# A change to a kernel

A Trainium2 kernel in raw Bass. Each change is traced through the code before it is run; then its result is given, and at the end why.

## The inputs

The reference program's inputs, by name, type and shape:

~~~text
x: float32 [32, 256, 256]
condB_t: float32 [32]
itok_B_34_63: int32 [32]
fside_Bx16xSxS_0: float32 [32, 16, 256, 256]
condB_dt: float32 [32]
condB_gatescore: float32 [32]
mask_Bx1xSxS_bk0: bool [32, 1, 256, 256]
L0_cond_W1: float32 [128, 512]
L0_cond_b1: float32 [512]
L0_cond_W2: float32 [512, 512]
L0_cond_b2: float32 [512]
L0_cond_Wsc: float32 [512, 256]
L0_cond_bsc: float32 [256]
L0_cond_Wsh: float32 [512, 256]
L0_cond_bsh: float32 [256]
L0_cond_gamma: float32 [256, 256]
L0_cond_beta: float32 [256, 256]
L0_cond_W_in: float32 [256, 256]
L0_cond_b_in: float32 [256]
L0_cond_W_out: float32 [256, 256]
L0_cond_b_out: float32 [256]
L1_cond_W_ada: float32 [256, 512]
L1_cond_b_ada: float32 [512]
L1_cond_Wq: float32 [256, 256]
L1_cond_bq: float32 [256]
L1_cond_Wk: float32 [256, 256]
L1_cond_bk: float32 [256]
L1_cond_Wv: float32 [256, 256]
L1_cond_bv: float32 [256]
L1_cond_Wo: float32 [256, 256]
L1_cond_bo: float32 [256]
L1_cond_W1: float32 [256, 1024]
L1_cond_b1: float32 [1024]
L1_cond_W2: float32 [1024, 256]
L1_cond_b2: float32 [256]
L1_cond_g2: float32 [256]
L1_cond_beta2: float32 [256]
L2_cond_A_grid: float32 [2, 256, 256]
L2_cond_B_grid: float32 [3, 256, 256]
L3_cond_Wq: float32 [256, 256]
L3_cond_bq: float32 [256]
L3_cond_Wk: float32 [256, 256]
L3_cond_bk: float32 [256]
L3_cond_Wv: float32 [256, 256]
L3_cond_bv: float32 [256]
L3_cond_Wo: float32 [256, 256]
L3_cond_bo: float32 [256]
L3_cond_W1: float32 [256, 1024]
L3_cond_b1: float32 [1024]
L3_cond_W2: float32 [1024, 256]
L3_cond_b2: float32 [256]
L3_cond_gamma1: float32 [256]
L3_cond_beta1: float32 [256]
L3_cond_gamma2: float32 [256]
L3_cond_beta2: float32 [256]
~~~

## The kernel

This version passes the check below. Parts that the changes do not touch are left out, as marked.

~~~python
import math
from contextlib import ExitStack
import numpy as np
import concourse.bass as bass
from concourse import mybir
F32 = mybir.dt.float32
F32R = mybir.dt.float32r
BF16 = mybir.dt.bfloat16
FP16 = mybir.dt.float16
U8 = mybir.dt.uint8
I32 = mybir.dt.int32
ALU = mybir.AluOpType
ACT = mybir.ActivationFunctionType
AX = mybir.AxisListType
NEG = -1.0e30
EPS = 1e-5
COLS = {}
_n = 0
for _name, _k in (("b_in", 2), ("bq1", 2), ("bk1", 2), ("bf1", 8), ("bq3", 2), ("bk3", 2), ("bf3", 8),
                  ("g2", 2), ("beta2", 2), ("ga1", 2), ("be1", 2), ("ga2", 2), ("be2", 2),
                  ("c1", 4), ("c2", 4), ("csc", 2), ("csh", 2), ("ada", 4),
                  ("fr0", 1), ("ph0", 1), ("pi0", 1), ("fr1", 1)):
    COLS[_name] = (_n, _n + _k)
    _n += _k
NCOL = _n
ROWS = {n: i for i, n in enumerate(("b_out", "bv1", "bo1", "b21", "bv3", "bo3", "b23"))}
SQUARE = {n: 8192 + 512 * i for i, n in enumerate(("W_in", "W_out", "o1", "o3", "q1", "k1", "v1", "q3", "k3", "v3"))}
class Engine:
    def __init__(self, eng, new_sem, name, cost, delay):
        self.eng, self.new_sem, self.name, self.cost, self.delay = eng, new_sem, name, cost, delay
        self.table = None
        self.seen = {}
        self.sem, self.count, self.n_sems = None, 0, 0
        self.at = 0.0
    def wait(self, tokens):
        for sem, value, _ in tokens:
            if self.seen.get(sem.name, 0) < value:
                self.seen[sem.name] = value
                self.eng.wait_ge(sem, value)
    def when(self, tokens, cost):
        self.at = max([self.at, *(x[2] for x in tokens)]) + cost
        return self.at
    def __call__(self, tokens, fn, cost=None, table=None):
        self.wait(tokens)
        cost = self.cost if cost is None else cost
        if table not in (None, self.table):
            self.table, cost = table, cost + 1.28
        if self.sem is None or self.count >= 4000:
            self.sem, self.count = self.new_sem(f"s_{self.name}{self.n_sems}"), 0
            self.n_sems += 1
        self.count += 1
        fn(self.eng).then_inc(self.sem, 1)
        return (self.sem, self.count, self.when(tokens, cost) + self.delay)
    def go(self, tokens, fn, cost=None, table=None):
        yield max([0.0, *(x[2] for x in tokens)]), self
        return self(tokens, fn, cost, table)
    def send(self, tokens, slot, out, in_, more=False, lag=2.3):
        yield max([0.0, *(x[2] for x in tokens)]), self
        return self.dma(tokens, slot, out, in_, more, lag)
    def dma(self, tokens, slot, out, in_, more=False, lag=2.3):
        self.wait(tokens if more else [*tokens, (slot[0], slot[1], 0.0)])
        slot[1] += 16
        self.eng.dma_start(out, in_).then_inc(slot[0], 16)
        return (slot[0], slot[1], self.when(tokens, self.cost) + lag)
class Buf:
    def __init__(self, t):
        self.t, self.free = t, []
class Ring:
    def __init__(self, tensors):
        self.bufs = [Buf(t) for t in tensors]
    def get(self):
        while not self.bufs:
            yield None
        return self.bufs.pop(0)
    def put(self, buf, tokens):
        buf.free = list(tokens)
        self.bufs.append(buf)
class Shared(Ring):
    def __init__(self, tensors, most):
        super().__init__(tensors)
        self.most, self.oldest, self.held, self.owner = most, 0, {}, {}
    def get(self, b):
        while not self.bufs or b != self.oldest and len(self.bufs) - 1 < self.most - self.held.get(self.oldest, 0):
            yield None
        buf = self.bufs.pop(0)
        self.held[b] = self.held.get(b, 0) + 1
        assert self.held[b] <= self.most
        self.owner[id(buf)] = b
        return buf
    def put(self, buf, tokens):
        self.held[self.owner[id(buf)]] -= 1
        super().put(buf, tokens)
def build(nc, A, OUT, scr, NB=32, NS=6):
    ctx = ExitStack()
    with ctx:
        def sb(name, shape, dt=F32):
            return ctx.enter_context(nc.sbuf_tensor(name, shape, dt))
        def sem(name):
            return ctx.enter_context(nc.semaphore(name))
        def slot(name):
            return [sem(name), 0]
        PE, DV, AC, PL, SP = (Engine(e, sem, n, c, s) for e, n, c, s in (
# ... lines 103 to 109 left out
        er, eg = sb("er", [128, 16]), sb("eg", [128, 16])
        Gm = sb("Gm", [128, 1024])
        rows = sb("rows", [128, len(ROWS) * 256])
        cols = sb("cols", [128, NCOL])
# ... lines 114 to 117 left out
        MU = [sb(f"MU{i}", [128, 512], U8) for i in range(2)]
        MN = sb("MN", [128, 512], BF16)
        BT = [sb(f"BT{i}", [128, 1024]) for i in range(3)]
        Qs = [sb(f"Qs{i}", [128, 512], F32R) for i in range(2)]
        Ks = [sb(f"Ks{i}", [128, 1024], F32R) for i in range(2)]
        U = Shared([sb(f"U{i}", [128, 512]) for i in range(34)], 8)
        SM = Ring([sb(f"SM{i}", [128, 16]) for i in range(8)])
        PB = Ring([sb(f"PB{i}", [128, 512]) for i in range(4)])
        PH = Ring([sb(f"PH{i}", [128, 512], FP16) for i in range(4)])
        PO = Ring([sb(f"PO{i}", [128, 512], FP16) for i in range(4)])
        VP = Ring([sb(f"VP{i}", [128, 2 * 16 * 52], BF16) for i in range(3)])
        mx = [sb(f"mx{i}", [128, 64]) for i in range(2)]
        RD = Ring([sb(f"RD{i}", [128, 128]) for i in range(2)])
        bank = [ctx.enter_context(nc.psum_tensor(f"bank{i}", [128, 512], F32)) for i in range(8)]
        LB, SB_, TB, VB = Ring(bank[0:3]), Ring(bank[3:5]), Ring(bank[5:7]), Ring(bank[7:8])
# ... lines 133 to 142 left out
        def col(name, i=0):
            a = COLS[name][0] + i
            return cols[:, a:a + 1]
        def row(name):
            return rows[:, ROWS[name] * 256:ROWS[name] * 256 + 256]
        def row2(name):
            return row(name).unsqueeze(1).broadcast_to([128, 2, 256])
        def v2(t):
            return t[:, :].rearrange("p (a n) -> p a n", a=2)
        def f32(t):
            return t[:, :].bitcast(F32)
        def wide(v):
            return v.unsqueeze(1).broadcast_to([128, 2, 256])
        t_id0 = PL([], lambda e: e.memset(ident[:, :], 0.0))
        t_c0 = PL([], lambda e: e.memset(caus[:, :], 0.0))
        t_id = PL([t_id0], lambda e: e.affine_select(out=ident[:, :], in_=ident[:, :], compare_op=ALU.not_equal,
                                                     fill=1.0, base=0, pattern=[[-1, 128]], channel_multiplier=1))
        t_caus = PL([t_c0], lambda e: e.affine_select(out=caus[:, 128:256], in_=caus[:, 128:256],
                                                      compare_op=ALU.is_ge, fill=NEG, base=0,
                                                      pattern=[[-1, 128]], channel_multiplier=1))
# ... lines 163 to 178 left out
        def run(g):
            try:
                while True:
                    next(g)
            except StopIteration as e:
                return e.value
        def embed(xc, t_in, freq, phase, phase2, out, n):
# ... lines 186 to 190 left out
            t = DV([t] + sm[2].free, lambda e: e.tensor_scalar(y, e0, 1 / (2 * math.pi), phase, ALU.mult, ALU.add))
            t = DV([t] + sm[1].free, lambda e: e.tensor_scalar(k, y, 12582912.0, 12582912.0, ALU.add, ALU.subtract))
            for c in (c1, c2, c3):
                t = DV([t], lambda e, c=c: e.scalar_tensor_tensor(out=e0, in0=k, scalar=-c, in1=e0,
# ... lines 195 to 201 left out
        def half_silu(z, t_z, out):
            h = run(U.get(0))
            n = z.shape[-1]
            t = AC([t_z] + h.free, lambda e: e.activation(h.t[:, 0:n], z, ACT.Tanh))
            t = DV([t], lambda e: e.scalar_tensor_tensor(out=out, in0=h.t[:, 0:n], scalar=1.0, in1=z,
                                                         op0=ALU.add, op1=ALU.mult))
            U.put(h, [t])
            return t
# ... lines 210 to 214 left out
        t_tv = SP.dma([], d_cst[1], tv[:, 0, :], A["t"].unsqueeze(0).broadcast_to([128, 32]))
        t_ti = SP.dma([], d_cst[1], ti[:, :], A["itok"].unsqueeze(0).broadcast_to([128, 32]), True)
        for g, (a, z) in enumerate(((0, 5), (5, 9), (9, 11))):
            for i in range(a, z):
# ... lines 219 to 221 left out
        SP.dma([], d_cst[3], gT[:, :], A["gT"])
        t_gb = SP.dma([], d_cst[3], bT[:, :], A["bT"], True)
        n_w = Wf.shape[1]
        t_wf = SP.dma([], d_w[0], Wf[:, 8192:n_w], A["wf"][:, 8192:n_w])
# ... lines 226 to 231 left out
        t = DV([t], lambda e: e.tensor_scalar(tv[:, 3, :], tv[:, 2, :], 0.01, None, ALU.mult))
        t = DV([t], lambda e: e.tensor_scalar(tv[:, 4, :], tv[:, 3, :], 1024.0, 1024.0, ALU.add, ALU.subtract))
        t = DV([t], lambda e: e.tensor_tensor(tv[:, 5, :], tv[:, 3, :], tv[:, 4, :], ALU.subtract))
        t = DV([t], lambda e: e.scalar_tensor_tensor(out=tv[:, 6, :], in0=tv[:, 4, :], scalar=-100.0, in1=tv[:, 2, :],
                                                     op0=ALU.mult, op1=ALU.add))
# ... lines 237 to 243 left out
        def small_lin(waits, n_out, n_k, weight, rhs, evac):
            b = run(LB.get())
            for m in range(n_out):
                def mm(e, m=m):
                    for k in range(n_k):
                        last = e.matmul(b.t[:, m * 32:m * 32 + 32], weight(k, m), rhs(k),
                                        start=(k == 0), stop=(k == n_k - 1))
                    return last
                t = PE(waits + b.free, mm)
            t = evac(b.t, t)
            LB.put(b, [t])
            return t
        def evac_half(name, n, dst, plus):
            def go(ps, t):
                for m in range(n):
                    t2 = DV([t, t_cols], lambda e, m=m: e.tensor_scalar(dst[:, m, :], ps[:, m * 32:m * 32 + 32],
                                                                        col(name, m), plus, ALU.add, ALU.mult))
                return t2
            return go
# ... lines 263 to 279 left out
        b_ = run(LB.get())
        def mm(e):
            for k in range(2):
                last = e.matmul(b_.t[0:32, :], hc[:, 8 + k, :], CWA[k].t[:, :],
                                start=(k == 0), stop=(k == 1))
            return last
        t_cond = PE([t, t_cw[2]] + b_.free, mm)
        t = DV([t_cond, t_ab0], lambda e: e.tensor_tensor(adar[:, :], b_.t[0:32, :], adab[:, :], ALU.add))
        LB.put(b_, [t])
# ... lines 289 to 296 left out
        def load_x():
            for b in range(NB):
                while b > state["started"] + 1:
                    yield None
                xt = yield from U.get(b)
                t = yield from SP.send(xt.free, d_x[b % 2], xt.t[:, :], A["xT"][b])
                t_x[b] = (xt, t)
        def edges(t, base):
            v = t[:, :].rearrange("p (a n) -> p a n", a=2)
            return [v[:, :, 252 * i:252 * i + 4] for i in range(2)]
        def e4(t, i):
            return t.rearrange("p (a i j) -> p a i j", a=2, i=2)[:, :, i, :]
        def several(b, n):
            got = []
            for _ in range(n):
                got.append((yield from U.get(b)))
            return got
        late = {}
        def load_rest():
            late["w1"] = yield from SP.send([], d_w[5], Wf[:, 0:4096], A["wf"][:, 0:4096])
            t_G = yield from SP.send([], d_w[1], Gm[:, :], A["G"])
            yield from SP.send([], d_cst[5], cA0[:, :], A["A"][0])
            yield from SP.send([], d_cst[5], cB0[:, :], A["B"][0], True)
            s = yield from several(-1, 4)
            a1, b1, b2, ce = (x.t for x in s)
            w = [x for y in s for x in y.free]
            yield from SP.send(w, d_cst[5], a1[:, :], A["A"][1], True)
            yield from SP.send(w, d_cst[5], b1[:, :], A["B"][1], True)
            yield from SP.send(w, d_cst[5], b2[:, :], A["B"][2], True)
            t = yield from SP.send(w, d_cst[5], ce[:, 0:48], A["edge"], True)
            t_cf = yield from DV.go([t], lambda e: e.tensor_tensor(cP[:, :], b1[:, :], a1[:, :], ALU.subtract))
            t_cf = yield from DV.go([t_cf], lambda e: e.tensor_scalar(cP[:, :], cP[:, :], 0.5, None, ALU.mult))
            t_cf = yield from DV.go([t], lambda e: e.tensor_tensor(cM[:, :], b1[:, :], a1[:, :], ALU.add))
# ... lines 330 to 340 left out
            late["w3"] = yield from SP.send([], d_w[0], Wf[:, 4096:8192], A["wf"][:, 4096:8192])
            late["stencil"] = t_G, t_cf
        def lin_T(name, X, waits):
            b = yield from LB.get()
            a = SQUARE[name]
            def mm(e):
                for m in range(2):
                    for k in range(2):
                        w = Wf[:, a + k * 256 + m * 128:a + k * 256 + m * 128 + 128]
                        last = e.matmul(b.t[:, m * 256:m * 256 + 256], w, X.t[:, k * 256:k * 256 + 256],
                                        start=(k == 0), stop=(k == 1))
                return last
            return b, (yield from PE.go(waits + [t_wf] + b.free, mm, 1.8))
        def lin_N(name, X, waits):
            b = yield from LB.get()
            a = SQUARE[name]
            def mm(e):
                for m in range(2):
                    for k in range(2):
                        x = X.t[:, k * 256 + m * 128:k * 256 + m * 128 + 128]
                        last = e.matmul(b.t[:, m * 256:m * 256 + 256], x, Wf[:, a + k * 256:a + k * 256 + 256],
                                        start=(k == 0), stop=(k == 1))
                return last
            return b, (yield from PE.go(waits + [t_wf] + b.free, mm, 1.8))
        def split(u, t_u, h):
            hi, lo = (x.t[:, :].bitcast(F32R) for x in (h, u))
            t = yield from AC.go([t_u] + h.free, lambda e: e.activation(hi, u.t[:, :], ACT.Copy))
            return (yield from PL.go([t], lambda e: e.tensor_tensor(lo, u.t[:, :], h.t[:, :], ALU.subtract)))
        def turn(x, t_x):
            b = yield from LB.get()
            def mm(e):
                for d in range(2):
                    for s in range(2):
                        last = e.transpose(b.t[:, d * 256 + s * 128:d * 256 + s * 128 + 128],
                                           x[:, s * 256 + d * 128:s * 256 + d * 128 + 128], ident[:, :])
                return last
            return b, (yield from PE.go([t_x, t_id] + b.free, mm, 0.48))
        def rstd(v, out, t_v):
            t = yield from PL.go([t_v], lambda e: e.tensor_scalar(out, v, EPS, 1.0, ALU.add, ALU.mult), 0.15)
            return (yield from PL.go([t, t_mh], lambda e: e.tensor_tensor(out, out, mh[:, 0:out.shape[-1]], ALU.pow), 0.57))
        def norm_tokens(x, t_x, out, w_out):
            m = yield from SM.get()
# ... lines 383 to 388 left out
            for s in range(2):
                t3 = yield from DV.go([t] + w_out, lambda e, s=s: e.tensor_scalar(
                    out[:, s * 256:s * 256 + 256], x[:, s * 256:s * 256 + 256], mv[:, 2 * s:2 * s + 1],
                    st[:, s:s + 1], ALU.subtract, ALU.mult), 0.32)
            SM.put(m, [t3])
            return t3
        def norm_all(x, t_x, b, release):
# ... lines 396 to 403 left out
            k = yield from LB.get()
            t = yield from PE.go([t, t_ones] + k.free, lambda e: e.matmul(k.t[:, 0:2], ones[:, :], mv, start=True, stop=True), 0.15)
            t = yield from DV.go([t], lambda e: e.tensor_copy(g, k.t[:, 0:2]), 0.15)
            LB.put(k, [t])
            t = yield from DV.go([t], lambda e: e.scalar_tensor_tensor(out=v, in0=g[:, 0:1], scalar=g[:, 0:1], in1=g[:, 1:2],
                                                         op0=ALU.mult, op1=ALU.subtract), 0.1)
            t = yield from DV.go([t], lambda e: e.tensor_scalar(v, v, -1.0, None, ALU.mult), 0.1)
            t_rs = yield from rstd(v, rs, t)
            t = yield from DV.go([t, t_gb] + u.free, lambda e: e.scalar_tensor_tensor(
                out=u.t[:, :], in0=x[:, :], scalar=g[:, 0:1], in1=gT[:, :], op0=ALU.subtract, op1=ALU.mult))
            release(t)
            t = yield from DV.go([t, t_rs], lambda e: e.scalar_tensor_tensor(
# ... lines 416 to 427 left out
        def add(rank, generator):
            live.append([rank, None, generator])
# ... lines 430 to 446 left out
        def mask_biases():
            last = []
            for n in range(8 * NB):
                while n not in loaded:
# ... lines 451 to 454 left out
                if n % 8 == 0:
                    t_mn = yield from PL.go([t_m, *last], lambda e: e.tensor_scalar(MN[:, :], MU[m][:, :], NEG, None, ALU.mult),
                                            1.9)
                    state["mu"][m] = [t_mn]
                t = yield from PL.go([t_b, t_mn], lambda e: e.tensor_tensor(
                    bt, bt, MN[:, :].unsqueeze(1).broadcast_to([128, 2, 512]), ALU.add), 2.1)
                state["bt"][n], last = t, [t]
        def heads(x, b, ctx_, V, Qt, Kt, waits):
            causal = x == 3
# ... lines 464 to 467 left out
            mxt, mx_i = mx[number % 2], number % 2
            t_q, t_k, t_v = waits
            stacks = {}
            pairs = [(j, et) for j in range(4) for et in range(2)]
            def stack():
                for j in range(4):
# ... lines 474 to 482 left out
                    for c, src in enumerate((Kt[0], Kt[0], Kt[1])):
                        for h in range(2):
                            p, s = 32 * c + 16 * h, 32 * j + 16 * h
                            t = yield from SP.send(w, d_st[i], q3(f32(Ks[i]))[p:p + 16, :, 256 * h:256 * h + 256],
                                       q3(src.t[:, :])[s:s + 16, :, :], True)
                    stacks[j] = (t, i)
                for r in (*Qt, *Kt):
# ... lines 490 to 494 left out
            def until(ready):
                while not ready():
                    yield None
            def score(n):
# ... lines 499 to 502 left out
                for q in range(2):
                    sbk = yield from SB_.get()
                    w = 128 if causal and q == 0 else 256
                    def mm(e):
                        o = sbk.t[:, 0:2 * w].rearrange("p (h k) -> p h k", h=2)
                        return e.matmul(o, Qs[i][0:96, et * 256 + q * 128:et * 256 + q * 128 + 128], k2[:, :, 0:w],
                                        start=True, stop=True)
                    t = yield from PE.go([t_st] + sbk.free, mm, 0.22)
                    banks.append((sbk, t, w))
                if et == 1:
# ... lines 513 to 539 left out
            def exponent(n):
                for q in range(2):
                    yield from until(lambda: sums)
                    pb, tms, w = sums.pop(0)
                    te = []
                    for h in range(2):
                        c, o = 4 * n + 2 * q + h, pb.t[:, h * 256:h * 256 + w]
                        te.append((yield from AC.go([tms[h]], lambda e: e.activation(
                            o, o, ACT.Exp, scale=-1.0, bias=mxt[:, c:c + 1]), 0.4 if w == 256 else 0.29, "exp")))
                    probs.setdefault(n, []).append((pb, te))
                if n == 7:
                    state["mx"][mx_i] = te[1:]
            def flip(n):
                yield from until(lambda: len(probs.get(n, ())) == 2)
                P = probs.pop(n)
                for h in range(2):
                    tb = yield from TB.get()
                    def mm(e):
                        for c, (k, q) in enumerate(blocks):
                            last = e.transpose(tb.t[:, c * 128:c * 128 + 128],
                                               P[q][0].t[:, h * 256 + k * 128:h * 256 + k * 128 + 128], ident[:, :])
                        return last
                    t = yield from PE.go([P[0][1][h], P[1][1][h], t_id] + tb.free, mm, 0.12 * len(blocks))
                    turned.append((tb, t))
                for pb, _ in P:
                    PB.put(pb, [t])
            def high(n):
                for h in range(2):
                    yield from until(lambda: turned)
                    ph = yield from PH.get()
                    tb, t = turned.pop(0)
                    th = yield from AC.go([t] + ph.free, lambda e: e.activation(ph.t[:, 0:w_all], tb.t[:, 0:w_all],
                                                                                ACT.Copy), 0.36 if causal else 0.46)
                    highs.append((tb, ph, th))
            def low(n):
                for h in range(2):
                    yield from until(lambda: highs)
                    po = yield from PO.get()
                    tb, ph, th = highs.pop(0)
                    tl = yield from DV.go([th] + po.free, lambda e: e.tensor_tensor(
                        po.t[:, 0:w_all], tb.t[:, 0:w_all], ph.t[:, 0:w_all], ALU.subtract), 0.47 if causal else 0.6)
                    TB.put(tb, [tl])
                    pieces.setdefault(n, []).append((ph, po, th, tl))
            def product(n):
# ... lines 584 to 588 left out
                for h, (ph, po, th, tl) in enumerate(pieces.pop(n)):
                    head = 8 * et + 2 * j + h
                    def mm(e):
                        for q in range(2):
                            ks = [(c, k) for c, (k, qq) in enumerate(blocks) if qq == q]
                            o = (q * 4 + et * 2 + h) * 64
                            for i, (c, k) in enumerate(ks):
                                vv = V.t[:, (k * 16 + head) * 52:(k * 16 + head) * 52 + 49]
                                e.matmul(vb.t[:, o:o + 49], ph.t[:, c * 128:c * 128 + 128], vv,
                                         start=(i == 0), stop=False)
                                last = e.matmul(vb.t[:, o:o + 49], po.t[:, c * 128:c * 128 + 128], vv,
                                                start=False, stop=(i == len(ks) - 1))
                        return last
                    t = yield from PE.go([th, tl, t_v] + vb.free, mm, 0.025 * 2 * len(blocks))
                    PH.put(ph, [t])
                    PO.put(po, [t])
# ... lines 605 to 623 left out
            def in_turn(k):
                while state["stage"][k] != number:
                    yield None
                if k == 0:
                    yield from stack()
                else:
                    assert state["stage"][3] >= number - 1
                    for n in range(len(pairs)):
                        yield from stages[k - 1](n)
                state["stage"][k] += 1
            for k in range(8):
                add(0 if k == 0 else 1 - 0.01 * k + 0.001 * b, in_turn(k))
            while state["stage"][7] <= number:
                yield None
            VP.put(V, [pv["t"]])
            return ctx_, pv["t"]
        def qkv(x, b, h, t_h):
            while x == 1 and state["turn"] != b:
                yield None
            ctx_ = yield from U.get(b)
            us = yield from several(b, 4)
            V = yield from VP.get()
            res, toks = [], []
            for i, (name, sc) in enumerate((("q", 0.25), ("k", 1.0))):
                u, hi = us[i], us[2 + i]
                k, t = yield from lin_T(f"{name}{x}", h, [t_h])
                for m in range(2):
                    t2 = yield from AC.go([t, t_cols] + u.free, lambda e: e.activation(
                        u.t[:, m * 256:m * 256 + 256], k.t[:, m * 256:m * 256 + 256], ACT.Identity,
                        scale=sc, bias=col(f"b{name}{x}", m)), 0.36)
                LB.put(k, [t2])
                t3 = yield from split(u, t2, hi)
                res.append((hi, u))
                toks.append(t3)
            k, t = yield from lin_N(f"v{x}", h, [t_h])
            u = h
            t2 = yield from DV.go([t, t_rows], lambda e: e.tensor_tensor(v2(u.t), v2(k.t), row2(f"bv{x}"), ALU.add))
            LB.put(k, [t2])
            for s in range(2):
                vs = V.t[:, s * 832:s * 832 + 832].rearrange("p (h c) -> p h c", c=52)
                us = u.t[:, s * 256:s * 256 + 256].rearrange("p (h d) -> p h d", d=16)
                ta = yield from AC.go([t2] + V.free, lambda e, vs=vs, us=us: e.activation(vs[:, :, 0:16], us, ACT.Copy), 0.31)
                tb = yield from PL.go([ta], lambda e, vs=vs, us=us: e.tensor_tensor(us, us, vs[:, :, 0:16], ALU.subtract), 0.63)
                tc = yield from AC.go([tb], lambda e, vs=vs, us=us: e.activation(vs[:, :, 16:32], us, ACT.Copy), 0.31)
                td = yield from PL.go([tc], lambda e, vs=vs, us=us: e.tensor_tensor(vs[:, :, 32:48], us, vs[:, :, 16:32],
                                                                      ALU.subtract), 0.63)
            U.put(u, [td])
            return ctx_, V, res[0], res[1], (toks[0], toks[1], td)
        def proj_out(b, name, c, t_c, res, t_res):
            h = yield from U.get(b)
            k, t = yield from turn(c.t, t_c)
            U.put(c, [t])
            t = yield from AC.go([t] + h.free, lambda e: e.activation(h.t[:, :], k.t[:, :], ACT.Copy))
            LB.put(k, [t])
            k, t = yield from lin_N(name, h, [t])
            U.put(h, [t])
            t = yield from DV.go([t, t_res], lambda e: e.tensor_tensor(res.t[:, :], k.t[:, :], res.t[:, :], ALU.add))
            LB.put(k, [t])
            return t
        def ffn(x, b, h, t_h, w1, w2, bias):
            while f"w{x}" not in late:
                yield None
            t_wf = late[f"w{x}"]
            act, ts = (yield from several(b, 4)), []
            us = yield from several(b, 2 if x == 1 else 0)
            for g in range(4):
                k, a = (yield from LB.get()), act[g]
                def mm(e):
                    for f in range(2):
                        for d in range(2):
                            c = w1 * 2048 + d * 1024 + (2 * g + f) * 128
                            last = e.matmul(k.t[:, f * 256:f * 256 + 256], Wf[:, c:c + 128],
                                            h.t[:, d * 256:d * 256 + 256], start=(d == 0), stop=(d == 1))
                    return last
                t = yield from PE.go([t_h, t_wf] + k.free, mm, 1.8)
                for f in range(2):
                    t2 = yield from AC.go([t, t_cols] + a.free, lambda e, f=f: e.activation(
                        a.t[:, f * 256:f * 256 + 256], k.t[:, f * 256:f * 256 + 256], ACT.Identity,
                        scale=0.5 if x == 1 else 1.0, bias=col(bias, 2 * g + f)), 0.35)
                LB.put(k, [t2])
                ts.append(t2)
            U.put(h, [t])
            for g in range(4):
                a = act[g]
                if x == 1:
                    u = us[g % 2]
                    t = yield from AC.go([ts[g]] + u.free, lambda e: e.activation(u.t[:, :], a.t[:, :], ACT.Tanh,
                                                                                  scale=1.702), None, "exp")
                    ts[g] = yield from DV.go([t], lambda e: e.scalar_tensor_tensor(
                        out=a.t[:, :], in0=u.t[:, :], scalar=1.0, in1=a.t[:, :], op0=ALU.add, op1=ALU.mult))
                    u.free = [ts[g]]
                elif g == 0:
                    ts[0] = yield from AC.go(ts, lambda e: e.activation(a.t[:, :], a.t[:, :], ACT.Gelu), None, "gelu")
                else:
                    ts[g] = AC([ts[g]], lambda e: e.activation(a.t[:, :], a.t[:, :], ACT.Gelu), None, "gelu")
            for u in us:
                U.put(u, u.free)
            acc = yield from LB.get()
            for g in range(4):
                a = act[g]
                def mm(e):
                    for f in range(2):
                        for q in range(2):
                            c = w2 * 2048 + (2 * g + f) * 256
                            last = e.matmul(acc.t[:, q * 256:q * 256 + 256],
                                            a.t[:, f * 256 + q * 128:f * 256 + q * 128 + 128], Wf[:, c:c + 256],
                                            start=(g == 0 and f == 0 and q == 0), stop=(g == 3 and f == 1),
                                            skip_group_check=True)
                    return last
                t = yield from PE.go([ts[g], t_wf] + acc.free, mm, 1.8)
                U.put(a, [t])
            return acc, t
        def scaled_turn(b, x, t_x, gn, bn):
            h = yield from U.get(b)
            k, t = yield from turn(x.t, t_x)
            U.put(x, [t])
            for d in range(2):
                t2 = yield from AC.go([t, t_cols] + h.free, lambda e, d=d: e.activation(
                    h.t[:, d * 256:d * 256 + 256], k.t[:, d * 256:d * 256 + 256], ACT.Identity,
                    scale=col(gn, d), bias=col(bn, d)), 0.45)
            LB.put(k, [t2])
            return h, t2
        def stream(b):
            state["started"] = b
            while b not in t_x:
                yield None
            xt, t_in = t_x.pop(b)
            u, t = yield from norm_all(xt.t, t_in, b, lambda t: U.put(xt, [t]))
            y = yield from U.get(b)
            k, t = yield from lin_T("W_in", u, [t])
            U.put(u, [t])
            for m in range(2):
                t2 = yield from AC.go([t, t_cols] + y.free, lambda e, m=m: e.activation(
                    y.t[:, m * 256:m * 256 + 256], k.t[:, m * 256:m * 256 + 256], ACT.Identity, bias=col("b_in", m)),
                    0.4)
            LB.put(k, [t2])
            xn = yield from U.get(b)
            t_in = yield from SP.send(xn.free, d_xn[b % 2], xn.t[:, :], A["x"][b])
            u, t = yield from norm_all(y.t, t2, b, lambda t: U.put(y, [t]))
            t_xb = yield from PL.go([t_in, t_rows], lambda e: e.tensor_tensor(v2(xn.t), v2(xn.t), row2("b_out"), ALU.add))
            ab = yield from U.get(b)
            t_ab = yield from SP.send([t_scr] + ab.free, d_ab[b % 2], ab.t[:, :],
                                      scr[b, :].unsqueeze(0).broadcast_to([128, 512]))
            k, t = yield from lin_N("W_out", u, [t])
            U.put(u, [t])
            x1 = xn
            t1 = yield from DV.go([t, t_xb], lambda e: e.tensor_tensor(x1.t[:, :], k.t[:, :], xn.t[:, :], ALU.add))
            LB.put(k, [t1])
            t = yield from norm_tokens(x1.t, t1, x1.t, [])
            t = yield from PL.go([t, t_ab], lambda e: e.tensor_tensor(v2(x1.t), v2(x1.t), wide(ab.t[:, 0:256]), ALU.mult))
            t = yield from PL.go([t], lambda e: e.tensor_tensor(v2(x1.t), v2(x1.t), wide(ab.t[:, 256:512]), ALU.add))
            U.put(ab, [t])
            h = yield from U.get(b)
            k, t2 = yield from turn(x1.t, t)
            th = yield from AC.go([t2] + h.free, lambda e: e.activation(h.t[:, :], k.t[:, :], ACT.Copy))
            LB.put(k, [th])
            t_r = yield from PL.go([t, t2, t_rows], lambda e: e.tensor_tensor(v2(x1.t), v2(x1.t), row2("bo1"), ALU.add))
            w = yield from qkv(1, b, h, th)
            c, t = yield from heads(1, b, *w)
            t3 = yield from proj_out(b, "o1", c, t, x1, t_r)
            n = yield from U.get(b)
            t = yield from norm_tokens(x1.t, t3, n.t, n.free)
            t_r = yield from PL.go([t3, t, t_rows], lambda e: e.tensor_tensor(v2(x1.t), v2(x1.t), row2("b21"), ALU.add))
            h, t = yield from scaled_turn(b, n, t, "g2", "beta2")
            acc, t = yield from ffn(1, b, h, t, 0, 1, "bf1")
            f = x1
            t_f = yield from DV.go([t, t_r], lambda e: e.tensor_tensor(f.t[:, :], acc.t[:, :], f.t[:, :], ALU.add))
            LB.put(acc, [t_f])
            while "stencil" not in late:
                yield None
            t_G, t_cf = late["stencil"]
            def inner(x, a, z):
                return v2(x)[:, :, a:z]
            p = yield from U.get(b)
            m = yield from U.get(b)
            r = yield from U.get(b)
            w1 = yield from U.get(b)
            s = yield from SM.get()
            t_p = yield from PL.go([t_f, t_cf] + p.free, lambda e: e.tensor_tensor(p.t[:, :], f.t[:, :], cP[:, :], ALU.mult))
            t_m = yield from PL.go([t_f, t_cf] + m.free, lambda e: e.tensor_tensor(m.t[:, :], f.t[:, :], cM[:, :], ALU.mult))
            def edge(coef, out, t_out):
                ts = []
                for q in range(2):
                    ev = e4(s.t[:, 0:16], q)
                    ta = yield from DV.go([t_f, t_cf] + s.free, lambda e, q=q, ev=ev: e.tensor_tensor(ev, edges(f.t, 0)[q],
                                                                                  e4(coef[:, :], q), ALU.mult), 0.08)
                    ts.append((yield from DV.go([ta, t_out], lambda e, q=q, ev=ev: e.tensor_reduce(
                        v2(out)[:, :, 255 * q:255 * q + 1], ev.unsqueeze(2), AX.X, ALU.add), 0.08)))
                return ts
            t_r = yield from DV.go([t_f, t_cf] + r.free, lambda e: e.tensor_tensor(r.t[:, :], f.t[:, :], cB[:, :], ALU.mult))
            t_rr = yield from DV.go([t_r, t_p], lambda e: e.tensor_tensor(inner(r.t, 1, 255), inner(r.t, 1, 255),
                                                            inner(p.t, 2, 256), ALU.add))
            t_rr = yield from DV.go([t_rr, t_m], lambda e: e.tensor_tensor(inner(r.t, 1, 255), inner(r.t, 1, 255),
                                                             inner(m.t, 0, 254), ALU.add))
            t_re = yield from edge(er, r.t, t_r)
            t_h = yield from PL.go([t_f, t_rr], lambda e: e.tensor_tensor(p.t[:, :], f.t[:, :], cH[:, :], ALU.mult))
            t_a = yield from PL.go([t_f, t_rr], lambda e: e.tensor_tensor(m.t[:, :], f.t[:, :], cA0[:, :], ALU.mult))
            t_w1 = yield from DV.go([t_h] + w1.free, lambda e: e.tensor_tensor(inner(w1.t, 1, 255), inner(p.t, 2, 256),
                                                                 inner(p.t, 0, 254), ALU.subtract))
            t_we = yield from edge(eg, w1.t, t_re[1])
            SM.put(s, t_we)
            t_w1 = yield from DV.go([t_a, t_w1] + t_we, lambda e: e.tensor_tensor(w1.t[:, :], w1.t[:, :], m.t[:, :], ALU.subtract))
            U.put(m, [t_w1])
            t_w2 = yield from PL.go([t_f, t_w1], lambda e: e.tensor_tensor(p.t[:, :], f.t[:, :], cB0[:, :], ALU.mult))
            k = yield from LB.get()
            def mm(e):
                for q in range(2):
                    n = 0
                    for a, w in ((0, w1), (1, p)):
                        for kt in range(2):
                            c = a * 512 + kt * 256 + q * 128
                            last = e.matmul(k.t[:, q * 256:q * 256 + 256], Gm[:, c:c + 128],
                                            w.t[:, kt * 256:kt * 256 + 256], start=(n == 0), stop=(n == 3))
                            n += 1
                return last
            t = yield from PE.go([t_w1, t_w2, t_G] + k.free, mm, 3.8)
            for q in (w1, p):
                U.put(q, [t])
            t = yield from DV.go([t, t_rr] + t_re, lambda e: e.tensor_tensor(r.t[:, :], k.t[:, :], r.t[:, :], ALU.add))
            LB.put(k, [t])
            t = yield from DV.go([t, t_cols], lambda e: e.scalar_tensor_tensor(out=r.t[:, :], in0=r.t[:, :], scalar=dtb[:, b:b + 1],
                                                                 in1=f.t[:, :], op0=ALU.mult, op1=ALU.add))
            t_f = yield from DV.go([t, t_w2], lambda e: e.tensor_scalar(f.t[:, :], r.t[:, :], 0.0, None, ALU.max), 0.34)
            t = yield from norm_tokens(f.t, t_f, r.t, [])
            h, t = yield from scaled_turn(b, r, t, "ga1", "be1")
            y = yield from U.get(b)
            t_r = yield from PL.go([t_f, t_rows] + y.free, lambda e: e.tensor_tensor(v2(y.t), v2(f.t), row2("bo3"), ALU.add))
            w = yield from qkv(3, b, h, t)
            c, t = yield from heads(3, b, *w)
            t3 = yield from proj_out(b, "o3", c, t, y, t_r)
            n = yield from U.get(b)
            t = yield from norm_tokens(y.t, t3, n.t, n.free)
            t_r = yield from PL.go([t3, t, t_rows], lambda e: e.tensor_tensor(v2(y.t), v2(y.t), row2("b23"), ALU.add))
            t_r = yield from PL.go([t_r], lambda e: e.tensor_tensor(y.t[:, :], y.t[:, :], f.t[:, :], ALU.subtract))
            h, t = yield from scaled_turn(b, n, t, "ga2", "be2")
            acc, t = yield from ffn(3, b, h, t, 2, 3, "bf3")
            t = yield from DV.go([t, t_r], lambda e: e.tensor_tensor(y.t[:, :], acc.t[:, :], y.t[:, :], ALU.add))
            LB.put(acc, [t])
            t = yield from DV.go([t, t_cols], lambda e: e.scalar_tensor_tensor(out=y.t[:, :], in0=y.t[:, :], scalar=gtb[:, b:b + 1],
                                                                 in1=f.t[:, :], op0=ALU.mult, op1=ALU.add))
            U.put(f, [t])
            U.put(y, [(yield from SP.send([t], d_out[b % 2], OUT[b], y.t[:, :]))])
            done.add(b)
            while U.oldest in done:
                U.oldest += 1
        def batches(first, me):
            for b in range(first, NB, NS):
                me[0] = 2 + 0.001 * b
                yield from stream(b)
        add(0, load_x())
        add(0, load_rest())
        add(0, load_biases())
        add(0, mask_biases())
        for b in range(NS):
            live.append([2 + 0.001 * b, None, None])
            live[-1][2] = batches(b, live[-1])
        while live:
            best, moved = None, False
            for x in sorted(live, key=lambda x: x[0]):
                while x[1] is None:
                    try:
                        x[1] = next(x[2])
                    except StopIteration:
                        live.remove(x)
                        moved = True
                        break
                    if x[1] is None:
                        break
                    moved = True
                if x[1] is not None:
                    key = max(x[1][0], x[1][1].at), x[0]
                    if best is None or key < best[0]:
                        best = key, x
            if best is not None:
                x = best[1]
                x[1] = None
                try:
                    x[1] = next(x[2])
                except StopIteration:
                    live.remove(x)
            elif not moved:
                raise AssertionError("the streams wait for each other")
        SP.wait([(x[0], x[1], 0.0) for x in (*d_out, d_scr)])
def _tiles(a, p=128):
    k = a.shape[0] // p
    return np.ascontiguousarray(a.reshape(k, p, a.shape[1]).transpose(1, 0, 2)).reshape(p, -1)
def _cols(v):
    return v.reshape(-1, 128).T
def _layout(i):
    f = np.float32
    half0 = np.exp(np.arange(64, dtype=f) * f(-math.log(10000.0) / 63)).astype(f)
    half1 = np.exp(np.arange(128, dtype=f) * f(-math.log(10000.0) / 127)).astype(f)
    one = lambda v: v.reshape(128, 1)
    late = np.arange(128) >= 64
    cols = {
        "b_in": _cols(i["L0_cond_b_in"]), "bq1": _cols(i["L1_cond_bq"]), "bk1": _cols(i["L1_cond_bk"]),
        "bf1": _cols(i["L1_cond_b1"]), "bq3": _cols(i["L3_cond_bq"]), "bk3": _cols(i["L3_cond_bk"]),
        "bf3": _cols(i["L3_cond_b1"]), "g2": _cols(i["L1_cond_g2"]), "beta2": _cols(i["L1_cond_beta2"]),
        "ga1": _cols(i["L3_cond_gamma1"]), "be1": _cols(i["L3_cond_beta1"]), "ga2": _cols(i["L3_cond_gamma2"]),
        "be2": _cols(i["L3_cond_beta2"]), "c1": _cols(i["L0_cond_b1"]), "c2": _cols(i["L0_cond_b2"]),
        "csc": _cols(i["L0_cond_bsc"]), "csh": _cols(i["L0_cond_bsh"]), "ada": _cols(i["L1_cond_b_ada"]),
        "fr0": one(np.concatenate([half0, half0])), "ph0": one(np.where(late, f(0.25), f(0))),
        "pi0": one(np.where(late, f(math.pi / 2), f(0))), "fr1": one(half1),
    }
    G = np.zeros((256, 256), f)
    G2 = np.zeros((256, 256), f)
    for s in range(1, 255):
        G[s, s - 1], G[s, s + 1] = -0.5, 0.5
        G2[s, s - 1], G2[s, s], G2[s, s + 1] = 0.5, -1.0, 0.5
    G[0, 0:3], G[255, 253:256] = (-1.5, 2.0, -0.5), (0.5, -2.0, 1.5)
    G2[0, 0:4], G2[255, 252:256] = (1.0, -2.5, 2.0, -0.5), (-0.5, 2.0, -2.5, 1.0)
    edge = np.array([[1.5, -2, 0.5, 0, 0, -0.5, 2, -1.5], [1, -2.5, 2, -0.5, -0.5, 2, -2.5, 1],
                     [-1.5, 2, -0.5, 0, 0, 0.5, -2, 1.5]], f)
    edge = np.broadcast_to(np.repeat(edge[:, None, :], 2, axis=1).reshape(1, 48), (128, 48))
    B = i["x"].shape[0]
    grid = lambda a: np.ascontiguousarray(a.reshape(-1, 2, 128, 256).transpose(0, 2, 1, 3)).reshape(-1, 128, 512)
    flip = lambda a: np.ascontiguousarray(a.transpose(1, 0).reshape(2, 128, 256).transpose(1, 0, 2)).reshape(128, 512)
    heads = np.array([[j * 2 + h for h in range(2)] for j in (0, 4, 1, 5, 2, 6, 3, 7)])
    fs = i["fside_Bx16xSxS_0"].reshape(B, 16, 2, 128, 256)[:, heads]
    return {
        "x": grid(i["x"]),
        "xT": np.ascontiguousarray(i["x"].transpose(0, 2, 1).reshape(B, 2, 128, 256).transpose(0, 2, 1, 3)).reshape(B, 128, 512),
        "bias": np.ascontiguousarray(fs.transpose(0, 1, 4, 2, 3, 5)).reshape(B, 8, 128, 1024),
        "mask": np.ascontiguousarray(i["mask_Bx1xSxS_bk0"].reshape(B, 2, 128, 256).transpose(0, 2, 1, 3))
        .reshape(B, 128, 512),
        "cols": np.ascontiguousarray(np.concatenate([cols[n] for n in COLS], axis=1)),
        "rows": np.concatenate([i[n] for n in ("L0_cond_b_out", "L1_cond_bv", "L1_cond_bo", "L1_cond_b2",
                                               "L3_cond_bv", "L3_cond_bo", "L3_cond_b2")]),
        "dt": i["condB_dt"], "gate": i["condB_gatescore"], "t": i["condB_t"], "itok": i["itok_B_34_63"],
        "wc": np.concatenate([i["L0_cond_W1"], _tiles(i["L0_cond_W2"]),
                              _tiles(np.concatenate([i["L0_cond_Wsc"], i["L0_cond_Wsh"]], axis=1)),
                              _tiles(i["L1_cond_W_ada"])], axis=1),
        "wf": np.concatenate([_tiles(i[n]) for n in (
            "L1_cond_W1", "L1_cond_W2", "L3_cond_W1", "L3_cond_W2",
            "L0_cond_W_in", "L0_cond_W_out", "L1_cond_Wo", "L3_cond_Wo",
            "L1_cond_Wq", "L1_cond_Wk", "L1_cond_Wv", "L3_cond_Wq", "L3_cond_Wk", "L3_cond_Wv")], axis=1),
        "b_ada": i["L1_cond_b_ada"],
        "gT": flip(i["L0_cond_gamma"]), "bT": flip(i["L0_cond_beta"]),
        "G": np.concatenate([_tiles(np.ascontiguousarray(G.T)), _tiles(np.ascontiguousarray(G2.T))], axis=1),
        "edge": np.ascontiguousarray(edge), "A": grid(i["L2_cond_A_grid"]), "B": grid(i["L2_cond_B_grid"]),
    }
def kernel(**inputs):
    import concourse.bacc as bacc
    from concourse.bass_utils import run_bass_kernel_spmd
    arrays = {f"in_{n}": np.ascontiguousarray(a) for n, a in _layout({k: np.asarray(v) for k, v in inputs.items()}).items()}
    B = arrays["in_x"].shape[0]
    nc = bacc.Bacc("TRN2", target_bir_lowering=False, num_devices=1)
    A = {n[3:]: nc.dram_tensor(n, a.shape, mybir.dt.from_np(a.dtype), kind="ExternalInput").ap()
         for n, a in arrays.items()}
    out = nc.dram_tensor("out_0", (B, 128, 512), F32, kind="ExternalOutput").ap()
    scr = nc.dram_tensor("ada_rows", (32, 512), F32, kind="Internal").ap()
    build(nc, A, out, scr, B)
    r = run_bass_kernel_spmd(nc, [arrays], core_ids=[0])
    o = np.asarray(r.results[0]["out_0"])
    return np.ascontiguousarray(o.reshape(B, 128, 2, 256).transpose(0, 2, 1, 3)).reshape(B, 256, 256)
~~~

## The check

Each version is built for the chip and then run in the instruction-level simulator with its race detector on. The run must end, and the outputs must be finite and agree with the reference within bounds. A version can fail by a data race, a semaphore race, a deadlock, NaN or inf, wrong values, a read of memory that it has not written, or a refusal by the build. The simulator fills memory that was never written with NaN and refuses most reads of bytes that still belong to an earlier tile. The race detector takes semaphore waits and drains, with what follows from them, as order. Queue order serves between TensorE's matmuls and transposes, except in the row-tile case below; on another engine it does not order a compute instruction's write after an earlier compute instruction's read, whatever the distance. It also counts as data races, when nothing orders them, two engines on one PSUM bank and 32-partition quadrant, reads included; two matmuls from different row tiles of one tiling mode into one bank and quadrant; and two Pool instructions in which different Q7 cores both read or both write the same 16 partitions, the cores being counted from each operand's start partition. A wait on an engine's compute instruction covers its earlier compute instructions. Most reads of SBUF or PSUM bytes last written under another tensor's name are refused, padding included.

## Change 1, to the kernel above

~~~diff
--- before.py
+++ after.py
@@ -823,21 +823,23 @@
             t_we = yield from edge(eg, w1.t, t_re[1])
             SM.put(s, t_we)
             t_w1 = yield from DV.go([t_a, t_w1] + t_we, lambda e: e.tensor_tensor(w1.t[:, :], w1.t[:, :], m.t[:, :], ALU.subtract))
-            U.put(m, [t_w1])
             t_w2 = yield from PL.go([t_f, t_w1], lambda e: e.tensor_tensor(p.t[:, :], f.t[:, :], cB0[:, :], ALU.mult))
+            t_v = yield from DV.go([t_w1, t_w2], lambda e: e.tensor_tensor(m.t[0:32, 256:512], p.t[0:32, 256:512],
+                                                                           w1.t[0:32, 256:512], ALU.add), 0.35)
+            t_v = yield from DV.go([t_w1, t_w2], lambda e: e.tensor_tensor(m.t[64:128, 0:256], p.t[64:128, 0:256],
+                                                                           w1.t[64:128, 0:256], ALU.subtract), 0.35)
             k = yield from LB.get()
             def mm(e):
-                for q in range(2):
-                    n = 0
-                    for a, w in ((0, w1), (1, p)):
-                        for kt in range(2):
-                            c = a * 512 + kt * 256 + q * 128
-                            last = e.matmul(k.t[:, q * 256:q * 256 + 256], Gm[:, c:c + 128],
-                                            w.t[:, kt * 256:kt * 256 + 256], start=(n == 0), stop=(n == 3))
-                            n += 1
+                for q, near in ((0, slice(0, 32)), (1, slice(64, 128))):
+                    o, c = k.t[:, q * 256:q * 256 + 256], q * 384
+                    e.matmul(o, Gm[:, c:c + 128], w1.t[:, q * 256:q * 256 + 256], start=True, stop=False)
+                    e.matmul(o, Gm[:, 512 + c:512 + c + 128], p.t[:, q * 256:q * 256 + 256], start=False, stop=False)
+                    z = 512 + (1 - q) * 256 + q * 128
+                    last = e.matmul(o, Gm[near, z:z + 128], m.t[near, (1 - q) * 256:(1 - q) * 256 + 256],
+                                    start=False, stop=True)
                 return last
-            t = yield from PE.go([t_w1, t_w2, t_G] + k.free, mm, 3.8)
-            for q in (w1, p):
+            t = yield from PE.go([t_w1, t_w2, t_v, t_G] + k.free, mm, 2.85)
+            for q in (w1, p, m):
                 U.put(q, [t])
             t = yield from DV.go([t, t_rr] + t_re, lambda e: e.tensor_tensor(r.t[:, :], k.t[:, :], r.t[:, :], ALU.add))
             LB.put(k, [t])
~~~

### Trace

1. The diff, in order.
 - `U.put(m, [t_w1])` is dropped, so the U buffer `m` is kept longer.
 - Two DV adds are new: `m.t[0:32, 256:512]` = p + w1, and `m.t[64:128, 0:256]` = p - w1.
 - `mm` goes from eight matmuls to six. Two of them contract over partitions 0:32 and 64:128 of `Gm` and `m`. All write the LB bank `k`.
 - The PE call also waits on `t_v`, with cost 2.85. `m` joins the release loop with the PE token.

2. Is the algebra the same? `_tiles(G.T)` puts G[q*128+j, kt*128+p] at `Gm[p, kt*256+q*128+j]`, and G2 sits 512 columns later.
 - For q=0, `c`=0 is block (kt 0, q 0) and 512+0 is its G2 twin. For q=1, `c`=384=256+128 is block (kt 1, q 1), and 896 is its twin. The old code used a*512+kt*256+q*128, which gives 0, 512, 384 and 896 for these. The diagonal blocks match, with `w1.t` and `p.t` columns q*256 equal to kt*256.
 - The dropped G blocks and partial G2 blocks are off-diagonal. For q=0, kt=1, outputs 0..127 read inputs 128..255. From `for s in range(1, 255)`, only s=127 reaches 128, with G=0.5 and G2=0.5. Row 0 reaches only 0..3. The term is 0.5*(w1+p) at input 128, partition 0.
 - `z` = 512+256+0 = 768, the G2 block (kt 1, q 0), with rows 0:32 and `m` columns 256:512. Those columns hold p+w1 for kt=1. This matches.
 - For q=1, kt=0, only s=128 reaches 127, with G=-0.5 and G2=0.5. Row 255 reaches only 252..255, all in kt=1. The term is 0.5*(p-w1) at partition 127. `z` = 512+0+128 = 640, the G2 block (kt 0, q 1), rows 64:128, `m` columns 0:256, which hold p-w1. This matches. All other rows in both slices multiply by zero.

3. Are the operands of the new adds written and finite? `p` is fully rewritten by `t_w2` from `f` and `cB0`. `w1` has columns 1..254 of each half written by the subtract of `p` slices, and columns 0 and 255 by `edge(eg, w1.t, ...)`. The full subtract at `t_w1` then rewrites it. The third matmul reads exactly the two rectangles of `m` that the adds write, so the old cA0 product left in the rest of `m` is never read. NaN multiplied by a zero weight is therefore not a concern.

4. Does anything race on `m`? Its earlier writer is PL (`t_a`), which `t_w1` waits on. Its earlier reader is the DV subtract `t_w1`, on the same engine as the new writer. Queue order would not be enough for that write after read, but both adds carry `[t_w1, t_w2]`. In `wait`, DV's `seen` for its own semaphore is below this value unless an earlier wait already covered it, so `wait_ge` is either issued or already satisfied. `t_w2` covers PL's write of `p` before DV reads it. The two adds touch disjoint partitions.

5. Only the second `t_v` is kept. Does PE still see the first add? Both are DV instructions, the first earlier in the queue, and a wait on an engine's compute instruction covers its earlier compute instructions. That also holds if the 4000 rollover falls between them. PE waits `[t_w1, t_w2, t_v, t_G]`, so `m`, `p`, `w1` and `Gm` are all ordered.

6. What of the next owners? `w1`, `p` and `m` are freed with the PE token. DV's new reads of `p` and `w1` precede `t_v`, which PE waited on, so a later writer waiting on PE also follows those reads. Later `r` and `f` operations do not touch `m`.

7. Are the row slices legal and ordered on TensorE? Both operands of each short matmul start on the same partition, 0 or 64, with K=32 and K=64. K=32 at 0 is row tile 0 of the 32-row mode. K=64 at 64 is the second tile of the 64-row mode. The rest of `mm` uses all 128 rows. The hazard in the Trainium skill's PSUM page is two writes from different row tiles of one tiling mode into one bank and quadrant. Here each partial mode occurs with one row tile only, across all streams too: the printed `score` matmul has K=96, not a tile at another offset of either mode. Had the second slice been 96:128, it would have paired with 0:32 in the 32-row mode, but it is 64:128. Queue order then serves.

8. Do the accumulation flags hold? q=0 issues start, middle, stop on columns 0:256, then q=1 issues start, middle, stop on 256:512. The PSUM page says the second start clears the bank's bits but not its data. Group q=0 has already ended, so its sums stay. A K=32 or K=64 matmul still outputs M=128 partitions, so it adds on all 128 rows of the group. 256 fp32 columns fit in the bank.

9. Are the DV adds legal? 32 partitions from 0 and 64 partitions from 64, fp32, all in SBUF. Both inputs and the output start in the same quadrant in each add, so neither is an instruction of the cross-quadrant kind that the VectorE page ties to a hang.

10. Can holding `m` longer deadlock? At this point the stream holds x1, p, m, r and w1, five of `most`=8. The next `U.get(b)` comes only after all three are released, in `scaled_turn`. While `m` is held, the stream waits for an LB bank. Printed LB holders release without asking for U in between. `put` decrements `held` once for `m`, so the count balances.

11. Do closures catch a wrong name? Inside `mm`, `q`, `near`, `o`, `c` and `z` are local. `m`, `p`, `w1` and `k` belong to the stream's frame and are not rebound before the deferred call runs. The loop `for q in (w1, p, m)` comes after it.

12. Forecast: no fault follows from the printed lines. The riskiest new accesses are the two partial-row matmuls into one bank, closed by `slice(0, 32)` and `slice(64, 128)` falling in different tiling modes. Next is the write into `m` behind DV's own read, closed by `[t_w1, t_w2]`. The values should agree up to rounding.

Verdict before the run: it passes the check (chance of passing: 87 in 100).

### Result

The version passed the check.

## Why change 1 passed

A near version failed with a data race:

~~~text
RaceCondition: Serialization hazard (Pool instruction with Q7 core 4 reading SBUF partitions 64-79 then Pool instruction with Q7 core 0 reading SBUF partitions 64-79): the earlier instruction is Pool instruction #145 and engine Pool is only synchronized with Pool instructions through #142 when the current instruction issues; two Q7 cores both reading, or both writing, the same 16 SBUF partitions at the same time can corrupt data and hang the Pool engine (seen on trn2 hardware). Make the Pool engine wait for the earlier instruction's completion before it issues the current one.
Earlier instruction:
[cut]
~~~

From that version to this one:

~~~diff
--- before.py
+++ after.py
@@ -825,8 +825,8 @@
             t_w1 = yield from DV.go([t_a, t_w1] + t_we, lambda e: e.tensor_tensor(w1.t[:, :], w1.t[:, :], m.t[:, :], ALU.subtract))
             t_w2 = yield from PL.go([t_f, t_w1], lambda e: e.tensor_tensor(p.t[:, :], f.t[:, :], cB0[:, :], ALU.mult))
-            t_v = yield from PL.go([t_w1, t_w2], lambda e: e.tensor_tensor(m.t[0:32, 256:512], p.t[0:32, 256:512],
-                                                                           w1.t[0:32, 256:512], ALU.add), 0.65)
-            t_v = yield from PL.go([t_w1, t_w2], lambda e: e.tensor_tensor(m.t[64:128, 0:256], p.t[64:128, 0:256],
-                                                                           w1.t[64:128, 0:256], ALU.subtract), 0.65)
+            t_v = yield from DV.go([t_w1, t_w2], lambda e: e.tensor_tensor(m.t[0:32, 256:512], p.t[0:32, 256:512],
+                                                                           w1.t[0:32, 256:512], ALU.add), 0.35)
+            t_v = yield from DV.go([t_w1, t_w2], lambda e: e.tensor_tensor(m.t[64:128, 0:256], p.t[64:128, 0:256],
+                                                                           w1.t[64:128, 0:256], ALU.subtract), 0.35)
             k = yield from LB.get()
             def mm(e):
~~~

The easiest place to break was the engine of the adds on `m.t[0:32, 256:512]` and `m.t[64:128, 0:256]`. On Pool, an operand starting at partition 64 gives partitions 64-79 to core 0. A full-width Pool operand gives them to core 4. The near version's message names exactly that: core 4 of instruction #145, then core 0, both reading 64-79, with Pool synchronized only through #142. The later instruction is likely the `m.t[64:128, 0:256]` subtract. The earlier one is likely a full-width Pool instruction of another stream, issued after `t_w2`; the message does not name the pair. The wait `[t_w1, t_w2]` covers Pool only up to `t_w2`, and `go` lets other streams issue in between.

With `DV.go`, no Q7 core takes part, so that line removes the hazard. The deciding rule comes from the check and the message: two cores must not both read the same 16 partitions unordered.

The rest holds by the code. `[t_w1, t_w2]` orders both adds, and PE waits on the last `t_v`, which covers the first add. In `mm`, the partial contractions use rows 0:32 and 64:128, which are tiles of different modes. Apart from G[127,128] and G[128,127], whose terms the adds on `m` carry, the omitted weights are zero: only these two (and their G2 twins) cross the halves.

On a chip. No chip run of this version is shown, and a pass in the simulator leaves that open.

The trace in hindsight. The forecast was right. Steps 2, 4, 5 and 7 decided it: the block algebra, the waits on `m`, the last `t_v` covering both adds, and the row tiles 0:32 and 64:128. Recounted: eight matmuls become six, `z` is 768 and 640, and five U buffers are held of eight. The trace never asked what a start at partition 64 would mean on Pool, so it did not name why `DV.go` matters. Step 7's claim about all streams rests partly on left-out lines of `score` and `product`. The pass settles its doubt about two row tiles in one bank for the checker only.

To carry over. When a partial-partition elementwise op that starts away from partition 0 is added beside full-width Pool work, check its engine: on Pool, cores count from the operand's start, and a wait on one earlier Pool token does not cover Pool instructions other streams issue after it.
